# Softmax-denominator reciprocals of the first GAT output stage moved from an SBUF tensor into unused PSUM columns

A Trainium2 kernel in raw Bass, reviewed for correctness before it was run.

## The reference

~~~python
import numpy as np
import jax
import jax.numpy as jnp
def _softmax(x, axis=-1):
    return jax.nn.softmax(x, axis=axis)
def _gelu(x):
    return jax.nn.gelu(x, approximate=True)
def _silu(x):
    return jax.nn.silu(x)
def _sigmoid(x):
    return jax.nn.sigmoid(x)
def _layernorm(x, axis=-1, eps=1e-05):
    m = jnp.mean(x, axis=axis, keepdims=True)
    v = jnp.var(x, axis=axis, keepdims=True)
    return (x - m) / jnp.sqrt(v + eps)
def _scatter_add(tgt, idx, src, axis=0):
    return tgt.at[idx].add(src)
def _segment_sum(src, seg, n):
    return jax.ops.segment_sum(src, seg, n)
kernel_name = 'mk_gnn_preln_d2_gnn_r8_1206c7'
def setup_inputs(seed: int=0):
    np.random.seed(seed)
    _w = jnp.asarray
    def _rec_inputs():
        import jax
        import jax.numpy as jnp
        _gk = jax.random.key(seed)
        x = -0.0003713 + 1 * jax.random.normal(jax.random.fold_in(_gk, 1), (12500, 256), jnp.float32)
        src = jax.random.randint(jax.random.fold_in(_gk, 2), (200000,), 0, 12500, jnp.int32)
        dst = jax.random.randint(jax.random.fold_in(_gk, 3), (200000,), 0, 12500, jnp.int32)
        _o = jnp.argsort(dst, stable=True)
        src = src[_o]
        dst = dst[_o]
        edge_attr_16 = -0.000153872 + 1.00011 * jax.random.normal(jax.random.fold_in(_gk, 12), (200000, 16), jnp.float32)
        edge_attr_4 = 0.0007022 + 0.999661 * jax.random.normal(jax.random.fold_in(_gk, 13), (200000, 4), jnp.float32)
        return (x, src, dst, edge_attr_16, edge_attr_4)
    x, src, dst, edge_attr_16, edge_attr_4 = _rec_inputs()
    def _L0_gnn_setup():
        import jax, jax.numpy as jnp
        import numpy as np
        N, E, C, R, HID = (6250, 62500, 64, 16, 64)
        key = jax.random.key(seed)
        ks = jax.random.split(key, 24)
        g = lambda k, shape, s=1.0: jax.random.normal(k, shape, dtype=jnp.float32) * s
        cs = C ** (-0.5)
        inp = {'h': g(ks[0], (N, 4 * C)), 'edge_index': jax.random.randint(ks[1], (2, E), 0, N), 'edge_sh': g(ks[2], (E, 4)), 'edge_rbf': g(ks[3], (E, R)), 'W_up0': g(ks[4], (C, C), cs), 'W_up1': g(ks[5], (C, C), cs), 'M1': g(ks[6], (R, HID), R ** (-0.5)), 'M2': g(ks[7], (HID, HID), HID ** (-0.5)), 'M3': g(ks[8], (HID, HID), HID ** (-0.5)), 'M4': g(ks[9], (HID, 4 * C), HID ** (-0.5)), 'W_lin0': g(ks[10], (C, C), cs), 'W_lin1': g(ks[11], (C, C), cs), 'Wsc0': g(ks[12], (C, C), cs), 'Wsc1': g(ks[13], (C, C), cs), 'Wc0': g(ks[14], (C, 5)), 'Wc1': g(ks[15], (C, 4)), 'WB0': g(ks[16], (C, C), cs), 'WB1': g(ks[17], (C, C), cs), 'gamma0': jnp.ones((C,), jnp.float32), 'beta0': jnp.zeros((C,), jnp.float32), 'gamma1': jnp.ones((C,), jnp.float32)}
        return inp
    _L0_gnn_all = _L0_gnn_setup()
    _L0_gnn_in = {k: v for k, v in _L0_gnn_all.items() if k in ('W_up0', 'W_up1', 'M1', 'M2', 'M3', 'M4', 'W_lin0', 'W_lin1', 'Wsc0', 'Wsc1', 'Wc0', 'Wc1', 'WB0', 'WB1', 'gamma0', 'beta0', 'gamma1')}
    del _L0_gnn_all
    def _L1_gnn_setup():
        import jax, jax.numpy as jnp
        import numpy as np
        N_NODES = 6250
        N_EDGES = 100000
        IN_FEATS = 256
        OUT_FEATS = 64
        HEADS = 4
        NEG_SLOPE = 0.2
        W_SCALE = 0.05
        def gat_layer(h, src, dst, W, al, ar, b):
            H, F = al.shape
            n = h.shape[0]
            feat = (h @ W).reshape(n, H, F)
            el = jnp.sum(feat * al[None], axis=-1)
            er = jnp.sum(feat * ar[None], axis=-1)
            e = jax.nn.leaky_relu(el[src] + er[dst], NEG_SLOPE)
            m = jax.ops.segment_max(e, dst, num_segments=n)
            ex = jnp.exp(e - m[dst])
            denom = jax.ops.segment_sum(ex, dst, num_segments=n)
            a = ex / denom[dst]
            msg = feat[src] * a[:, :, None]
            out = jax.ops.segment_sum(msg, dst, num_segments=n)
            out = out + b.reshape(1, H, F)
            out = jax.nn.elu(out)
            return out.reshape(n, H * F)
        key = jax.random.key(seed)
        ks = jax.random.split(key, 12)
        h = jax.random.normal(ks[0], (N_NODES, IN_FEATS), dtype=jnp.float32)
        src = jax.random.randint(ks[1], (N_EDGES,), 0, N_NODES, dtype=jnp.int32)
        dst = jax.random.randint(ks[2], (N_EDGES,), 0, N_NODES, dtype=jnp.int32)
        W1 = jax.random.normal(ks[3], (IN_FEATS, HEADS * OUT_FEATS), dtype=jnp.float32) * W_SCALE
        al1 = jax.random.normal(ks[4], (HEADS, OUT_FEATS), dtype=jnp.float32) * W_SCALE
        ar1 = jax.random.normal(ks[5], (HEADS, OUT_FEATS), dtype=jnp.float32) * W_SCALE
        b1 = jnp.zeros((HEADS * OUT_FEATS,), dtype=jnp.float32)
        W2 = jax.random.normal(ks[6], (HEADS * OUT_FEATS, HEADS * OUT_FEATS), dtype=jnp.float32) * W_SCALE
        al2 = jax.random.normal(ks[7], (HEADS, OUT_FEATS), dtype=jnp.float32) * W_SCALE
        ar2 = jax.random.normal(ks[8], (HEADS, OUT_FEATS), dtype=jnp.float32) * W_SCALE
        b2 = jnp.zeros((HEADS * OUT_FEATS,), dtype=jnp.float32)
        return {'h': h, 'src': src, 'dst': dst, 'W1': W1, 'al1': al1, 'ar1': ar1, 'b1': b1, 'W2': W2, 'al2': al2, 'ar2': ar2, 'b2': b2}
    _L1_gnn_all = _L1_gnn_setup()
    _L1_gnn_in = {k: v for k, v in _L1_gnn_all.items() if k in ('W1', 'al1', 'ar1', 'b1', 'W2', 'al2', 'ar2', 'b2')}
    del _L1_gnn_all
    return {'x': x, 'src': src, 'dst': dst, 'edge_attr_16': edge_attr_16, 'edge_attr_4': edge_attr_4, 'L0_gnn_W_up0': _L0_gnn_in['W_up0'], 'L0_gnn_W_up1': _L0_gnn_in['W_up1'], 'L0_gnn_M1': _L0_gnn_in['M1'], 'L0_gnn_M2': _L0_gnn_in['M2'], 'L0_gnn_M3': _L0_gnn_in['M3'], 'L0_gnn_M4': _L0_gnn_in['M4'], 'L0_gnn_W_lin0': _L0_gnn_in['W_lin0'], 'L0_gnn_W_lin1': _L0_gnn_in['W_lin1'], 'L0_gnn_Wsc0': _L0_gnn_in['Wsc0'], 'L0_gnn_Wsc1': _L0_gnn_in['Wsc1'], 'L0_gnn_Wc0': _L0_gnn_in['Wc0'], 'L0_gnn_Wc1': _L0_gnn_in['Wc1'], 'L0_gnn_WB0': _L0_gnn_in['WB0'], 'L0_gnn_WB1': _L0_gnn_in['WB1'], 'L0_gnn_gamma0': _L0_gnn_in['gamma0'], 'L0_gnn_beta0': _L0_gnn_in['beta0'], 'L0_gnn_gamma1': _L0_gnn_in['gamma1'], 'L1_gnn_W1': _L1_gnn_in['W1'], 'L1_gnn_al1': _L1_gnn_in['al1'], 'L1_gnn_ar1': _L1_gnn_in['ar1'], 'L1_gnn_b1': _L1_gnn_in['b1'], 'L1_gnn_W2': _L1_gnn_in['W2'], 'L1_gnn_al2': _L1_gnn_in['al2'], 'L1_gnn_ar2': _L1_gnn_in['ar2'], 'L1_gnn_b2': _L1_gnn_in['b2']}
def reference(x, src, dst, edge_attr_16, edge_attr_4, L0_gnn_W_up0, L0_gnn_W_up1, L0_gnn_M1, L0_gnn_M2, L0_gnn_M3, L0_gnn_M4, L0_gnn_W_lin0, L0_gnn_W_lin1, L0_gnn_Wsc0, L0_gnn_Wsc1, L0_gnn_Wc0, L0_gnn_Wc1, L0_gnn_WB0, L0_gnn_WB1, L0_gnn_gamma0, L0_gnn_beta0, L0_gnn_gamma1, L1_gnn_W1, L1_gnn_al1, L1_gnn_ar1, L1_gnn_b1, L1_gnn_W2, L1_gnn_al2, L1_gnn_ar2, L1_gnn_b2):
    import jax
    import jax.numpy as jnp
    def _L0_gnn_ref(h, edge_index, edge_sh, edge_rbf, W_up0, W_up1, M1, M2, M3, M4, W_lin0, W_lin1, Wsc0, Wsc1, Wc0, Wc1, WB0, WB1, gamma0, beta0, gamma1):
        import jax, jax.numpy as jnp
        import numpy as np
        N, E, C, R, HID = (6250, 62500, 64, 16, 64)
        n = h.shape[0]
        h0 = h[:, :C]
        h1 = h[:, C:].reshape(n, C, 3)
        up0 = h0 @ W_up0
        up1 = jnp.einsum('ncx,cd->ndx', h1, W_up1)
        r = jax.nn.silu(edge_rbf @ M1)
        r = jax.nn.silu(r @ M2)
        r = jax.nn.silu(r @ M3)
        tpw = (r @ M4).reshape(-1, 4, C)
        snd, rcv = (edge_index[0], edge_index[1])
        x0 = up0[snd]
        x1 = up1[snd]
        sh0 = edge_sh[:, 0]
        sh1 = edge_sh[:, 1:]
        inv3 = 1.0 / jnp.sqrt(jnp.float32(3.0))
        m0e = tpw[:, 0] * x0 * sh0[:, None] + tpw[:, 3] * jnp.einsum('ecx,ex->ec', x1, sh1) * inv3
        m1e = tpw[:, 1][:, :, None] * x0[:, :, None] * sh1[:, None, :] + tpw[:, 2][:, :, None] * x1 * sh0[:, None, None]
        msg0 = jax.ops.segment_sum(m0e, rcv, num_segments=n)
        msg1 = jax.ops.segment_sum(m1e, rcv, num_segments=n)
        A0 = msg0 @ W_lin0
        A1 = jnp.einsum('ncx,cd->ndx', msg1, W_lin1)
        sc0 = h0 @ Wsc0
        sc1 = jnp.einsum('ncx,cd->ndx', h1, Wsc1)
        vv = jnp.sum(A1 * A1, -1)
        B0 = Wc0[:, 0] * A0 + Wc0[:, 1] * A0 * A0 + Wc0[:, 2] * vv + Wc0[:, 3] * A0 ** 3 + Wc0[:, 4] * A0 * vv
        B1 = (Wc1[:, 0] + Wc1[:, 1] * A0 + Wc1[:, 2] * A0 * A0 + Wc1[:, 3] * vv)[..., None] * A1
        o0 = B0 @ WB0 + sc0
        o1 = jnp.einsum('ncx,cd->ndx', B1, WB1) + sc1
        eps = jnp.float32(1e-05)
        mu = jnp.mean(o0, 0)
        xc = o0 - mu
        var = jnp.mean(xc * xc, 0)
        n0 = xc * jax.lax.rsqrt(var + eps) * gamma0 + beta0
        nrm1 = jnp.mean(jnp.sum(o1 * o1, -1) / 3.0, 0)
        n1 = o1 * (jax.lax.rsqrt(nrm1 + eps) * gamma1)[None, :, None]
        return jnp.concatenate([n0, n1.reshape(n, 3 * C)], -1)
    def _L1_gnn_ref(h, src, dst, W1, al1, ar1, b1, W2, al2, ar2, b2):
        import jax, jax.numpy as jnp
        import numpy as np
        N_NODES = 6250
        N_EDGES = 100000
        IN_FEATS = 256
        OUT_FEATS = 64
        HEADS = 4
        NEG_SLOPE = 0.2
        W_SCALE = 0.05
        def gat_layer(h, src, dst, W, al, ar, b):
            H, F = al.shape
            n = h.shape[0]
            feat = (h @ W).reshape(n, H, F)
            el = jnp.sum(feat * al[None], axis=-1)
            er = jnp.sum(feat * ar[None], axis=-1)
            e = jax.nn.leaky_relu(el[src] + er[dst], NEG_SLOPE)
            m = jax.ops.segment_max(e, dst, num_segments=n)
            ex = jnp.exp(e - m[dst])
            denom = jax.ops.segment_sum(ex, dst, num_segments=n)
            a = ex / denom[dst]
            msg = feat[src] * a[:, :, None]
            out = jax.ops.segment_sum(msg, dst, num_segments=n)
            out = out + b.reshape(1, H, F)
            out = jax.nn.elu(out)
            return out.reshape(n, H * F)
        h = gat_layer(h, src, dst, W1, al1, ar1, b1)
        h = gat_layer(h, src, dst, W2, al2, ar2, b2)
        return h
    edge_index = jnp.stack([src, dst])
    h = jnp.maximum(_layernorm(x, axis=-1), 0.0)
    x = x + _L0_gnn_ref(h, edge_index, edge_attr_4, edge_attr_16, L0_gnn_W_up0, L0_gnn_W_up1, L0_gnn_M1, L0_gnn_M2, L0_gnn_M3, L0_gnn_M4, L0_gnn_W_lin0, L0_gnn_W_lin1, L0_gnn_Wsc0, L0_gnn_Wsc1, L0_gnn_Wc0, L0_gnn_Wc1, L0_gnn_WB0, L0_gnn_WB1, L0_gnn_gamma0, L0_gnn_beta0, L0_gnn_gamma1)
    h = jnp.maximum(_layernorm(x, axis=-1), 0.0)
    x = x + _L1_gnn_ref(h, src, dst, L1_gnn_W1, L1_gnn_al1, L1_gnn_ar1, L1_gnn_b1, L1_gnn_W2, L1_gnn_al2, L1_gnn_ar2, L1_gnn_b2)
    return x
_drawn_inputs = setup_inputs
def setup_inputs(seed=0):
    import zlib
    import numpy as np
    out = dict(_drawn_inputs(seed))
    spreads = {'L0_gnn_gamma0': (1.0, 0.2),
     'L0_gnn_beta0': (0.0, 0.1),
     'L0_gnn_gamma1': (1.0, 0.2),
     'L1_gnn_b1': (0.0, 0.1),
     'L1_gnn_b2': (0.0, 0.1)}
    factors = {'L1_gnn_al1': 8.0, 'L1_gnn_ar1': 60.555, 'L1_gnn_al2': 64.0, 'L1_gnn_ar2': 196.394}
    for name, (base, spread) in spreads.items():
        noise = np.random.default_rng([zlib.crc32(name.encode()), seed]).standard_normal(out[name].shape)
        drawn = base * np.exp(spread * noise) if base else spread * noise
        out[name] = jnp.asarray(drawn.astype(out[name].dtype))
    for name, factor in factors.items():
        out[name] = (out[name] * factor).astype(out[name].dtype)
    return out
~~~

## The kernel before

This version passed the check below.

Parts that the change does not touch are left out, as marked.

~~~python
from contextlib import ExitStack
import numpy as np
import concourse.bass as bass
from concourse import mybir
F32, I32, BF16 = mybir.dt.float32, mybir.dt.int32, mybir.dt.bfloat16
ALU, ACT = mybir.AluOpType, mybir.ActivationFunctionType
X = mybir.AxisListType.X
P = 128
N, E, C, H, HID, R = 12500, 200000, 64, 4, 64, 16
D = 4 * C
NT = -(-N // P)
NP_ = NT * P
NPAIR = NT // 2
NQUAD = -(-NT // 4)
VALID = N - (NT - 1) * P
HALF = 4 * P
SBT = 32
SB = -(-E // (SBT * P))
T = SB * SBT
EP = T * P
TG = 14
TP = T // TG
CH = EP // P
CE = -(-E // P)
EC = P * CE
LAST = CE - (SB - 1) * SBT
ENDS = [(SB - 2, 0, 16), (SB - 2, 16, SBT)] + [(SB - 1, t, min(t + m, LAST)) for t, m in ((0, 15), (15, 17)) if t < LAST]
FILLED = min(8, CE - (T - 8))
GR = D + 2 * H
FR = D + H
SPARE = 4
BIG = 1.0e30
SKIP = float(1 << 22)
EPS = 1e-5
# ... lines 35 to 58 left out
def program(nc, a, out):
# ... lines 60 to 62 left out
    with top:
# ... lines 64 to 67 left out
        def sb(ctx, name, shape, dt=F32):
            return ctx.enter_context(nc.sbuf_tensor(unique(name), shape, dt))
        def pb(ctx, name, shape, dt=F32):
            return ctx.enter_context(nc.psum_tensor(unique(name), shape, dt))
        def sem(name):
            q.sems.append(nc.alloc_semaphore(name=unique(name)))
            return q.sems[-1]
        def dram(name, shape, dt=F32):
            return nc.dram_tensor(name, shape, dt, kind="Internal").ap()
# ... lines 77 to 84 left out
        q.spare = 4 * P * D
        q.sums1_x = dram("sums1", (EP + 1, GR))
        q.sums1 = q.sums1_x[0:EC, :]
        q.er_start = dram("er_start", (EP, H))
# ... lines 89 to 119 left out
        with ExitStack() as c:
            q.oT = sb(c, "oT", [P, NQUAD, 4, 2 * P])
            q.we = sb(c, "we", [P, 2, GR])
            q.x = [sb(c, f"x{b}", [P, 4, D]) for b in range(3)]
            layer0_update(nc, q)
# ... lines 125 to 130 left out
def head(nc, q):
    a, sb, pb = q.a, q.sb, q.pb
    line = a["dst_line"]
    B, XB, EB = 3, 5, 4
    LAG = 6
# ... lines 136 to 414 left out
def layer0_edges(nc, q):
    a, sb, pb = q.a, q.sb, q.pb
    B = 4
    K = 2 * B
    BOTH = 3
# ... lines 420 to 693 left out
def stitch(nc, q):
    a, sb, pb = q.a, q.sb, q.pb
    CK, W = T // 4, SBT + 1
# ... lines 697 to 892 left out
def chunk_stitch(nc, q, name):
    sb, pb = q.sb, q.pb
    with ExitStack() as c:
        tl, hd = (sb(c, n, [P, GR]) for n in ("tl", "hd"))
        tT = sb(c, "tT", [P, 2, P])
        cb = sb(c, "cb", [P, 2, 1 + P])
# ... lines 899 to 911 left out
        AL, FH, FC = range(3)
        with nc.Block(no_gpsimd_drain=True) as block:
# ... lines 914 to 924 left out
            def _(eng):
# ... lines 926 to 937 left out
                eng.wait_ge(s_cmT, 1)
                eng.tensor_tensor(rows4[:, AL, :], tl[:, D + H:GR], pc[:, H:2 * H], ALU.subtract).then_inc(s_row, 1)
                eng.wait_ge(s_hd, 16)
                n = dv.up(eng.tensor_tensor(mx[:, :], hd[:, D + H:GR], pc[:, 0:H], ALU.max))
                eng.wait_ge(dv.sem, n)
                eng.tensor_tensor(rows4[:, FH, :], hd[:, D + H:GR], mx[:, :], ALU.subtract)
                eng.tensor_tensor(rows4[:, FC, :], pc[:, 0:H], mx[:, :], ALU.subtract).then_inc(s_row, 1)
                eng.wait_ge(s_exp, 1)
# ... lines 946 to 968 left out
            def _(eng):
                eng.wait_ge(s_tl, 16)
                eng.transpose(pm[:H, 0:P], tl[:, D + H:GR], q.ident[:, :]).then_inc(s_max, 1)
                eng.wait_ge(s_cm, 1)
                eng.transpose(pc[:, 0:H], cm[:, 0:P], q.ident[:H, :H])
# ... lines 974 to 1002 left out
def layer0_update(nc, q):
    a, sb, pb = q.a, q.sb, q.pb
    RB = 3
# ... lines 1006 to 1187 left out
                    eng.wait_ge(s_pA, g + 1)
                    eng.activation(a0[b][:, 0:w], pA[b][0][:, 0, 0:w], ACT.Copy)
                    for h in range(2):
                        ins = eng.activation(s4[b][:, h, :, 0:w], pA[b][h][:, :, 0:w], ACT.Square)
                    ins.then_inc(s_sq, 1)
                def results(g):
                    w = width(g)
                    eng.wait_ge(s_pO, g + 1)
                    if g > 0:
                        eng.wait_ge(s_o, g)
                    if g < NQUAD - 1:
                        eng.activation(bb[g % 2][:, 1:4, :], pO[:, 1:4, :], ACT.Square, accum_out=ss[:, g:g + 1])
                    else:
                        for k in range(2):
                            eng.activation(bb[g % 2][half(k), 1:4, 0:lastw(k)], pO[half(k), 1:4, 0:lastw(k)], ACT.Square, accum_out=ss[half(k), g:g + 1])
                    eng.activation(q.oT[:, g, :, 0:w], pO[:, :, 0:w], ACT.Copy).then_inc(s_o, 1)
                for g in range(NQUAD + 2):
                    if g < NQUAD:
                        across(g)
                    if 0 < g <= NQUAD:
                        squares(g - 1)
                    if g > 1:
                        results(g - 2)
                eng.wait_ge(s_stat, 1)
                eng.activation(q.stat[:, 0:1], mv[:, 1:2], ACT.Sqrt, bias=q.eps_c[:, 0:1])
                eng.activation(q.stat[:, 2:3], q.stat[:, 3:4], ACT.Sqrt, scale=1.0 / (3.0 * N), bias=q.eps_c[:, 0:1]).then_inc(s_rt, 1)
def layer0_norm_and_gat_nodes(nc, q):
    a, sb, pb = q.a, q.sb, q.pb
    B = 3
    with ExitStack() as c:
        we, x = q.we, q.x
        bias = sb(c, "bias", [P, GR])
        z = [sb(c, f"z{b}", [P, 4, D]) for b in range(2)]
        st, mv, rs = (sb(c, n, [P, 2, 4, w]) for n, w in (("st", 6), ("mv", 2), ("rs", 1)))
        hT = [sb(c, f"hT{b}", [P, 2, 4 * P]) for b in range(2)]
        f = [sb(c, f"f{b}", [P, 4, GR]) for b in range(2)]
        pN = pb(c, "pN", [P, 2, 4, P])
        pZ = pb(c, "pZ", [P, 2, 4 * P])
        pF = pb(c, "pF", [P, 4, 512])
        s_w = q.sem("n1_w")
        s_in, s_x1 = ([q.sem(f"n1_{n}{b}") for b in range(B)] for n in ("in", "x1"))
        s_tab, s_sc = ([q.sem(f"n1_{n}{b}") for b in range(2)] for n in ("tab", "sc"))
        s_n, s_pN, s_mv, s_rs, s_z, s_pZ, s_h, s_pF, s_f = (q.sem("n1_" + n) for n in ("n", "pN", "mv", "rs", "z", "pZ", "h", "pF", "f"))
        dv = Count(q.sem("n1_dv"))
        size = lambda g: len(tiles_of(g))
        nodes = lambda y, g: y.rearrange("(t p) d -> p t d", p=P)[:, 4 * g:4 * g + size(g), :]
        scattered = lambda g: 16 * sum(size(y) for y in range(g % 2, g + 1, 2))
        times = lambda g, n: g // n + 1
        with nc.Block(no_gpsimd_drain=True) as block:
            @block.sync
            def _(eng):
                def load(g):
                    eng.dma_start(x[g % B][:, 0:size(g), :], nodes(a["x"], g)).then_inc(s_in[g % B], 16)
                eng.dma_start(bias[:, 0:D], a["L1_gnn_b1"].partition_broadcast(P)).then_inc(s_w, 16)
                for g in range(NQUAD + 2):
                    if g < NQUAD:
                        eng.wait_ge(s_mv, g + 1)
                        eng.dma_start(nodes(q.x1_d, g), x[g % B][:, 0:size(g), :]).then_inc(s_x1[g % B], 16)
                    if 0 < g < NQUAD - 2:
                        eng.wait_ge(s_x1[(g + 2) % B], 16 * times(g - 1, B))
                        eng.wait_ge(s_z, g)
                        load(g + 2)
                    if g > 1:
                        y = g - 2
                        eng.wait_ge(s_f, y + 1)
                        eng.dma_start(nodes(q.table1, y), f[y % 2][:, 0:size(y), 0:FR]).then_inc(s_tab[y % 2], 16)
                        eng.dma_start(nodes(q.er_d, y), f[y % 2][:, 0:size(y), FR:GR]).then_inc(s_tab[y % 2], 16)
                for b in range(B):
                    eng.wait_ge(s_x1[b], 16 * times(NQUAD - 1 - b, B))
                for b in range(2):
                    eng.wait_ge(s_tab[b], 32 * times(NQUAD - 1 - b, 2))
            @block.gpsimd
            def _(eng):
                for g in range(NQUAD):
                    eng.wait_ge(s_f, g + 1)
                    for i, t in enumerate(tiles_of(g)):
                        eng.indirect_dma_start(out=q.er_start, out_offset=col(q.first_idx, t), in_=f[g % 2][:, i, FR:GR],
                                               in_offset=None, bounds_check=EP - 1, oob_is_err=False).then_inc(s_sc[g % 2], 16)
                for b in range(2):
                    eng.wait_ge(s_sc[b], scattered(NQUAD - 1 - (NQUAD - 1 - b) % 2))
            @block.vector
            def _(eng):
                eng.memset(bias[:, D:], 0.0)
                def normed(g):
                    b, m = g % 2, size(g) // 2
                    eng.wait_ge(s_pN, g + 1)
                    if g >= B:
                        eng.wait_ge(s_in[g % B], 16 * times(g - B, B))
                    if g > 1:
                        eng.wait_ge(s_z, g - 1)
                    for s in range(m):
                        xs = x[g % B][:, s:2 * m:m, :].rearrange("p k (a c) -> p k a c", c=C)
                        n = dv.up(eng.tensor_tensor(xs, xs, pN[:, s, :, :].rearrange("p a (k c) -> p k a c", c=C), ALU.add))
                    eng.wait_ge(dv.sem, n)
                    for i in range(2 * m):
                        n = dv.up(eng.bn_stats(st[:, b, i, :], x[g % B][:, i, :]))
                    eng.wait_ge(dv.sem, n)
                    for i in range(2 * m):
                        ins = eng.bn_aggr(mv[:, b, i, :], st[:, b, i, :])
                    ins.then_inc(s_mv, 1)
                    eng.wait_ge(s_rs, g + 1)
                    n = dv.up(eng.reciprocal(rs[:, b, 0:2 * m, 0], rs[:, b, 0:2 * m, 0]))
                    eng.wait_ge(dv.sem, n)
                    if g > 1:
                        eng.wait_ge(s_pZ, g - 1)
                    for i in range(2 * m):
                        ins = eng.tensor_scalar(z[b][:, i, :], x[g % B][:, i, :], mv[:, b, i, 0:1], rs[:, b, i, :], ALU.subtract, ALU.mult)
                    ins.then_inc(s_z, 1)
                def results(g):
                    m = size(g)
                    eng.wait_ge(s_pF, g + 1)
                    if g == 0:
                        eng.wait_ge(s_w, 16)
                    if g > 1:
                        eng.wait_ge(s_tab[g % 2], 32 * times(g - 2, 2))
                        eng.wait_ge(s_sc[g % 2], scattered(g - 2))
                    eng.tensor_tensor(f[g % 2][:, 0:m, :], pF[:, 0:m, 0:GR], bc(bias[:, :], 1, [P, m, GR]), ALU.add).then_inc(s_f, 1)
                for g in range(NQUAD + 2):
                    if g < NQUAD:
                        normed(g)
                    if g > 1:
                        results(g - 2)
            @block.tensor
            def _(eng):
                def back(g):
                    eng.wait_ge(s_n, g + 1)
                    if g > 0:
                        eng.wait_ge(s_mv, g)
                    for s in range(size(g) // 2):
                        for pl in range(4):
                            ins = eng.transpose(pN[:, s, pl, :], q.oT[:, g, pl, s * P:(s + 1) * P], q.ident[:, :])
                    ins.then_inc(s_pN, 1)
                def turned(g):
                    eng.wait_ge(s_z, g + 1)
                    if g > 0:
                        eng.wait_ge(s_h, g)
                    for i in range(size(g)):
                        for j in range(2):
                            ins = eng.transpose(pZ[:, j, i * P:(i + 1) * P], z[g % 2][:, i, j * P:(j + 1) * P], q.ident[:, :])
                    ins.then_inc(s_pZ, 1)
                def features(g):
                    eng.wait_ge(s_h, g + 1)
                    if g > 0:
                        eng.wait_ge(s_f, g)
                    for i in range(size(g)):
                        for j in range(2):
                            ins = eng.matmul(pF[:, i, 0:GR], hT[g % 2][:, j, i * P:(i + 1) * P], we[:, j, :], start=j == 0, stop=j == 1)
                    ins.then_inc(s_pF, 1)
                for g in range(NQUAD + 2):
                    if g < NQUAD:
                        back(g)
                    if g > 1:
                        features(g - 2)
                    if 0 < g <= NQUAD:
                        turned(g - 1)
            @block.scalar
            def _(eng):
                def normed(g):
                    w = size(g) // 2 * P
                    o = q.oT[:, g, :, 0:w]
                    eng.activation(o[:, 0, :], o[:, 0, :], ACT.Identity, scale=q.stat[:, 0:1], bias=q.stat[:, 1:2])
                    eng.activation(o[:, 1:4, :], o[:, 1:4, :], ACT.Copy, scale=q.stat[:, 2:3]).then_inc(s_n, 1)
                def root(g):
                    eng.wait_ge(s_mv, g + 1)
                    eng.activation(rs[:, g % 2, 0:size(g), :], mv[:, g % 2, 0:size(g), 1:2], ACT.Sqrt, bias=q.eps_c[:, 0:1]).then_inc(s_rs, 1)
                def relu(g):
                    n = size(g) * P
                    eng.wait_ge(s_pZ, g + 1)
                    if g > 1:
                        eng.wait_ge(s_pF, g - 1)
                    eng.activation(hT[g % 2][:, :, 0:n], pZ[:, :, 0:n], ACT.Relu).then_inc(s_h, 1)
                normed(0)
                for g in range(NQUAD + 2):
                    if g > 1:
                        relu(g - 2)
                    if g + 1 < NQUAD:
                        normed(g + 1)
                    if g < NQUAD:
                        root(g)
def gat_output(nc, q, n):
    a, sb, pb = q.a, q.sb, q.pb
    B, F = 4, 3
    with ExitStack() as c:
        rows = [sb(c, f"rows{b}", [P, 4, GR]) for b in range(B)]
        v = [sb(c, f"v{b}", [P, 4, D]) for b in range(B)]
        XB = n
        ex = [pb(c, f"ex{b}", [P, 4, D]) for b in range(XB)]
        s_row = [q.sem(f"o{n}_row{b}") for b in range(B)]
        s_v, s_ex, s_u = (q.sem(f"o{n}_" + y) for y in ("v", "ex", "u"))
        dv = Count(q.sem(f"o{n}_dv"))
        size = lambda g: len(tiles_of(g))
        nodes = lambda y, g: y.rearrange("(t p) d -> p t d", p=P)[:, 4 * g:4 * g + size(g), :]
        moved = lambda g, m: 16 * sum(size(y) for y in range(g % m, g + 1, m))
        times = lambda g, m: g // m + 1
        if n == 1:
            we = sb(c, "we", [P, 2, GR])
            bias = sb(c, "bias", [P, GR])
            alr, wt = sb(c, "alr", [P, 2, D]), sb(c, "wt", [P, 2, D])
            hT = [sb(c, f"hT{b}", [P, 2, 4 * P]) for b in range(2)]
            f = [sb(c, f"f{b}", [P, 4, GR]) for b in range(F)]
            rd = sb(c, "rd", [P, 2, 4, H])
            pZ = pb(c, "pZ", [P, 2, 4 * P])
            pF = pb(c, "pF", [P, 4, 512])
            s_w, s_we, s_pZ, s_h, s_pF, s_f = (q.sem(f"o{n}_" + y) for y in ("w", "we", "pZ", "h", "pF", "f"))
            s_tab, s_sc = ([q.sem(f"o{n}_{y}{b}") for b in range(F)] for y in ("tab", "sc"))
        else:
            rd = pb(c, "rd", [P, 2, 4, H])
            x1 = [sb(c, f"x1{b}", [P, 4, D]) for b in range(B)]
            s_x1, s_out = ([q.sem(f"o{n}_{y}{b}") for b in range(B)] for y in ("x1", "out"))
        with nc.Block(no_gpsimd_drain=n == 1) as block:
            @block.sync
            def _(eng):
                if n == 1:
                    eng.dma_start(bias[:, 0:D], a["L1_gnn_b2"].partition_broadcast(P)).then_inc(s_w, 16)
                    eng.dma_start(we[:, :, 0:D], a["L1_gnn_W2"].rearrange("(j p) c -> p j c", p=P)).then_inc(s_w, 16)
                    for k, y in enumerate(("al", "ar")):
                        eng.dma_start(alr[:, k, :], a[f"L1_gnn_{y}2"].rearrange("h c -> (h c)").partition_broadcast(P)).then_inc(s_w, 16)
                    for g in range(NQUAD):
                        eng.wait_ge(s_f, g + 1)
                        eng.dma_start(nodes(q.table1, g), f[g % F][:, 0:size(g), 0:FR]).then_inc(s_tab[g % F], 16)
                        eng.dma_start(nodes(q.er_d, g), f[g % F][:, 0:size(g), FR:GR]).then_inc(s_tab[g % F], 16)
                    for b in range(F):
                        eng.wait_ge(s_tab[b], 32 * ((NQUAD - b + F - 1) // F))
                else:
                    for g in range(B):
                        eng.dma_start(x1[g][:, 0:size(g), :], nodes(q.x1_d, g)).then_inc(s_x1[g], 16)
                    for g in range(NQUAD):
                        eng.wait_ge(s_u, g + 1)
                        eng.dma_start(nodes(q.out, g), v[g % B][:, 0:size(g), :]).then_inc(s_out[g % B], 16)
                        if g + B < NQUAD:
                            eng.dma_start(x1[g % B][:, 0:size(g + B), :], nodes(q.x1_d, g + B)).then_inc(s_x1[g % B], 16)
                    for b in range(B):
                        eng.wait_ge(s_out[b], 16 * ((NQUAD - b + B - 1) // B))
            @block.gpsimd
            def _(eng):
                def gather(g):
                    if g >= B:
                        eng.wait_ge(s_v, g - B + 1)
                    for i, t in enumerate(tiles_of(g)):
                        eng.indirect_dma_start(out=rows[g % B][:, i, :], out_offset=None, in_=q.sums1_x,
                                               in_offset=col(q.row_idx, t)).then_inc(s_row[g % B], 16)
                def scatter(g):
                    eng.wait_ge(s_f, g + 1)
                    for i, t in enumerate(tiles_of(g)):
                        eng.indirect_dma_start(out=q.er_start, out_offset=col(q.first_idx, t), in_=f[g % F][:, i, FR:GR],
                                               in_offset=None, bounds_check=EP - 1, oob_is_err=False).then_inc(s_sc[g % F], 16)
                for g in range(3):
                    gather(g)
                for g in range(NQUAD):
                    if g + 3 < NQUAD:
                        gather(g + 3)
                    if n == 1 and g > 1:
                        scatter(g - 2)
                if n == 1:
                    for g in (NQUAD - 2, NQUAD - 1):
                        scatter(g)
                    for g in range(NQUAD - F, NQUAD):
                        eng.wait_ge(s_sc[g % F], moved(g, F))
            @block.vector
            def _(eng):
                def scaled(g):
                    m, r, o = size(g), rows[g % B], v[g % B]
                    w = rd[:, g % 2, 0:m, :]
                    eng.wait_ge(s_row[g % B], moved(g, B))
                    if g > 1:
                        eng.wait_ge(s_v, g - 1)
                    k = dv.up(eng.reciprocal(w, r[:, 0:m, D:D + H]))
                    if n == 1 and g >= B:
                        eng.wait_ge(s_pZ, g - B + 1)
                    if n == 2 and g >= B:
                        eng.wait_ge(s_out[g % B], 16 * times(g - B, B))
                    eng.wait_ge(dv.sem, k)
                    k = dv.up(eng.tensor_tensor(o[:, 0:m, :].rearrange("p t (h c) -> p t h c", c=C), r[:, 0:m, 0:D].rearrange("p t (h c) -> p t h c", c=C),
                                                bc(w, 3, [P, m, H, C]), ALU.mult))
                    return k
                def least(g, k):
                    m, o, e = size(g), v[g % B], ex[g % XB]
                    eng.wait_ge(dv.sem, k)
                    eng.tensor_scalar(e[:, 0:m, :], o[:, 0:m, :], 0.0, None, ALU.min).then_inc(s_v, 1)
                def elu(g):
                    m, o, e = size(g), v[g % B], ex[g % XB]
                    eng.wait_ge(s_ex, g + 1)
                    if n == 1:
                        eng.scalar_tensor_tensor(o[:, 0:m, :], e[:, 0:m, :], -1.0, o[:, 0:m, :], ALU.add, ALU.max).then_inc(s_u, 1)
                    else:
                        k = dv.up(eng.scalar_tensor_tensor(e[:, 0:m, :], e[:, 0:m, :], -1.0, o[:, 0:m, :], ALU.add, ALU.max))
                        eng.wait_ge(s_x1[g % B], 16 * times(g, B))
                        eng.wait_ge(dv.sem, k)
                        eng.tensor_tensor(o[:, 0:m, 0:C], e[:, 0:m, 0:C], x1[g % B][:, 0:m, 0:C], ALU.add)
                        u, y = (z[:, 0:m, C:D].rearrange("p t (c x) -> p t c x", x=3) for z in (o, e))
                        eng.tensor_tensor(u, y, x1[g % B][:, 0:m, C:D].rearrange("p t (x c) -> p t c x", c=C), ALU.add).then_inc(s_u, 1)
                if n == 1:
                    eng.memset(bias[:, D:], 0.0)
                    eng.wait_ge(s_w, 64)
                    for k in range(2):
                        m = dv.up(eng.tensor_tensor(wt[:, :, :], we[:, :, 0:D], bc(alr[:, k, :], 1, [P, 2, D]), ALU.mult))
                        eng.wait_ge(dv.sem, m)
                        eng.tensor_reduce(we[:, :, D + k * H:D + (k + 1) * H],
                                          wt[:, :, :].rearrange("p j (h c) -> p j h c", c=C), X, ALU.add).then_inc(s_we, 1)
                        eng.wait_ge(s_we, k + 1)
                def results(g):
                    m = size(g)
                    eng.wait_ge(s_pF, g + 1)
                    if g >= F:
                        eng.wait_ge(s_tab[g % F], 32 * times(g - F, F))
                        eng.wait_ge(s_sc[g % F], moved(g - F, F))
                    eng.tensor_tensor(f[g % F][:, 0:m, :], pF[:, 0:m, 0:GR], bc(bias[:, :], 1, [P, m, GR]), ALU.add).then_inc(s_f, 1)
                least(0, scaled(0))
                for g in range(NQUAD + 2):
                    if g + 1 < NQUAD:
                        k = scaled(g + 1)
                        if n == 2:
                            least(g + 1, k)
                    if g < NQUAD:
                        elu(g)
                    if n == 1 and g + 1 < NQUAD:
                        eng.wait_ge(s_u, g + 1)
                        least(g + 1, k)
                    if n == 1 and g > 1:
                        results(g - 2)
            @block.scalar
            def _(eng):
                def exps(g):
                    eng.wait_ge(s_v, g + 1)
                    eng.activation(ex[g % XB][:, 0:size(g), :], ex[g % XB][:, 0:size(g), :], ACT.Exp).then_inc(s_ex, 1)
                def across(g):
                    m = size(g) * P
                    eng.wait_ge(s_pZ, g + 1)
                    if g > 1:
                        eng.wait_ge(s_pF, g - 1)
                    eng.activation(hT[g % 2][:, :, 0:m], pZ[:, :, 0:m], ACT.Copy).then_inc(s_h, 1)
                for g in range(NQUAD + 1):
                    if g < NQUAD:
                        exps(g)
                    if n == 1 and 0 < g <= NQUAD:
                        across(g - 1)
            if n == 1:
                @block.tensor
                def _(eng):
                    def turned(g):
                        eng.wait_ge(s_u, g + 1)
                        if g > 0:
                            eng.wait_ge(s_h, g)
                        for i in range(size(g)):
                            for j in range(2):
                                ins = eng.transpose(pZ[:, j, i * P:(i + 1) * P], v[g % B][:, i, j * P:(j + 1) * P], q.ident[:, :])
                        ins.then_inc(s_pZ, 1)
                    def features(g):
                        eng.wait_ge(s_h, g + 1)
                        if g > 0:
                            eng.wait_ge(s_f, g)
                        for i in range(size(g)):
                            for j in range(2):
                                ins = eng.matmul(pF[:, i, 0:GR], hT[g % 2][:, j, i * P:(i + 1) * P], we[:, j, :], start=j == 0, stop=j == 1)
                        ins.then_inc(s_pF, 1)
                    eng.wait_ge(s_we, 2)
                    for g in range(NQUAD + 1):
                        if g > 0:
                            features(g - 1)
                        if g < NQUAD:
                            turned(g)
def gat_edges(nc, q, n):
    a, sb, pb = q.a, q.sb, q.pb
    NQ, B, W = SBT // 4, 3, SBT + 1
    LOOPS = (SB - 2) // B
    SPAN = 224
    SPANS = -(-CE // SPAN)
    with ExitStack() as c:
        held = sb(c, f"held{n}", [P, H, CE])
        ini = sb(c, f"ini{n}", [P, H])
        ix = sb(c, f"ix_g{n}", [P, B, SBT], I32)
        gb = sb(c, f"gb_g{n}", [P, B, SBT, GR])
        ch = gb[:, B - 1, :, :].rearrange("p t f -> p (t f)")[:, 0:CE * H]
        ee, dn = (sb(c, f"{x}{n}", [P, H, W]) for x in ("ee", "dn"))
        fs, mm_, ww = (pb(c, f"{x}{n}", [P, H, W]) for x in ("fs", "mm_", "ww"))
        wv = [pb(c, f"wv{k}_{n}", [P, 4, D]) for k in range(2)]
        same = sb(c, f"same_g{n}", [P, SBT])
        end_masks = [[sb(c, f"end_{y}{x}_{n}", [P, H * (t1 - t0 + 1)], BF16) for y in ("add", "back", "mul")] for x, (_, t0, t1) in enumerate(ENDS)]
        acc = sb(c, f"acc_g{n}", [P, D])
        nm = lambda x: f"{x}_g{n}"
        s_ini, s_ch, s_held, s_none = (q.sem(nm(x)) for x in ("ini", "ch", "held", "none"))
        s_ix = [Signal(q.sem(nm(f"ix{p}")), inc=16) for p in range(B)]
        s_g = [Signal(q.sem(nm(f"g{p}")), per=SBT, inc=16) for p in range(B)]
        s_ge = [q.sem(nm(f"ge{x}")) for x in range(len(ENDS))]
        s_d = Signal(q.sem(nm("d")))
        s_w = Signal(q.sem(nm("w")))
        s_den = Signal(q.sem(nm("den")))
        s_seg = Signal(q.sem(nm("seg")), ahead=1)
        s_sum = Signal(q.sem(nm("sum")), per=NQ, ahead=2)
        s_st = [Signal(q.sem(nm(f"st{p}")), per=NQ, inc=16, ahead=1) for p in range(B)]
        s_dv = q.sem(nm("dv"))
        s_mask = q.sem(nm("mask"))
        out_v = q.sums1.rearrange("(p e) c -> p e c", p=P)
        quads = lambda t0, t1: [slice(t, min(t + 4, t1)) for t in range(t0, t1, 4)]
        summed = lambda x: s_sum.at(SB - 2, 0) + sum(len(quads(t0, t1)) for _, t0, t1 in ENDS[:x])
        line = lambda y, m: y[:, :, :].rearrange("p h t -> p (h t)")[:, 0:H * (m + 1)]
        heads = lambda y, m: line(y, m).rearrange("p (h t) -> p h t", h=H)
        assert SB % B == 1 and B == 3
        with nc.Block(no_gpsimd_drain=True) as block:
            @block.sync
            def _(eng):
                def indices(s, p):
                    eng.dma_start(ix[:, p, :], a["src_chunks"].rearrange("p (s t) -> s p t", t=SBT)[s, :, :]).then_inc(s_ix[p].sem, 16)
                def body(s, i, p, more):
# ... lines 1592 to 1610 left out
                eng.dma_start(q.sums1_x[EC:, 0:D], a[f"L1_gnn_b{n}"].unsqueeze(0).to_broadcast([EP + 1 - EC, D])).then_inc(s_none, 16)
                eng.dma_start(q.sums1_x[EC:EP, D:GR].rearrange("(p r) c -> p r c", p=P), bc(q.unit[:, :], 1, [P, (EP - EC) // P, GR - D])).then_inc(s_none, 16)
                eng.dma_start(q.sums1_x[EP:, D:GR], q.unit[0:1, :]).then_inc(s_none, 16)
                with eng.Fori(0, LOOPS) as i:
                    for p in range(B):
# ... lines 1616 to 1770 left out
def kernel(**inputs):
# ... lines 1772 to 1798 left out
    a = {k: nc.dram_tensor("in_" + k, v.shape, _mybir.dt.from_np(v.dtype), kind="ExternalInput").ap() for k, v in arrays.items()}
    out = nc.dram_tensor("out", (NP_, D), F32, kind="ExternalOutput").ap()
# ... lines 1801 to 1804 left out
~~~

## The change

In `gat_output` with `n == 1`, the reciprocals of the softmax denominators no longer have an SBUF tensor of their own. `rd` becomes a view of columns `GR:GR + 2 * H` of each bank of `pF`, which the feature matmuls leave unused. The normalising multiply then takes one operand from SBUF and one from PSUM, as the `n == 2` stage already does. No additional PSUM bank is needed: `ex`, `pZ` and `pF` already fill all eight.

~~~diff
--- before.py
+++ after.py
@@ -1384,11 +1384,11 @@
             bias = sb(c, "bias", [P, GR])
             alr, wt = sb(c, "alr", [P, 2, D]), sb(c, "wt", [P, 2, D])
             hT = [sb(c, f"hT{b}", [P, 2, 4 * P]) for b in range(2)]
             f = [sb(c, f"f{b}", [P, 4, GR]) for b in range(F)]
-            rd = sb(c, "rd", [P, 2, 4, H])
             pZ = pb(c, "pZ", [P, 2, 4 * P])
             pF = pb(c, "pF", [P, 4, 512])
+            rd = pF[:, :, GR:GR + 2 * H].rearrange("p t (b h) -> p b t h", b=2)
             s_w, s_we, s_pZ, s_h, s_pF, s_f = (q.sem(f"o{n}_" + y) for y in ("w", "we", "pZ", "h", "pF", "f"))
             s_tab, s_sc = ([q.sem(f"o{n}_{y}{b}") for b in range(F)] for y in ("tab", "sc"))
         else:
             rd = pb(c, "rd", [P, 2, 4, H])
~~~

## The check

The check is the build for the chip, then a run in the instruction-level simulator with its race detector on. The run must end, and the outputs must be finite and agree with the reference within bounds. The ways it can end:

A. it passes
B. a data race: two accesses to the same memory (SBUF, PSUM or DRAM) that nothing orders, a PSUM bank conflict among them
C. a semaphore race: a wait that different increments can meet, or an increment or clear that is not ordered with a wait and can change what the wait sees
D. deadlock or hang: instructions wait on each other for ever, whether the build finds the cycle, the simulator stops, or the run times out
E. NaN or inf turns up in an output or on the way
F. wrong values: finite, but they differ from the reference by more than the check allows
G. a read of memory that was never written or still holds another tile's data, or an access out of bounds
H. the build refuses the kernel: no space, an operand or instruction that the hardware rules do not allow, or a check of the builder such as low-precision accumulation
I. the chip stops the program with an error

## The review, before the run

**Layout.** `GR` is 264, so `rd` covers fp32 columns 264 to 271 of each 512-column row of `pF`. Each row is one 2 KiB bank. The matmuls write `pF[:, i, 0:GR]` and `results` reads `pF[:, 0:m, 0:GR]`, so no bytes overlap.

The rearrange `"p t (b h) -> p b t h"` splits 8 into 2 by 4. `rd[:, g % 2, 0:m, :]` is still `[P, m, H]`, which fits `bc(w, 3, ...)`.

**Operand rules.** The reciprocal writes fp32 to PSUM. The multiply has one PSUM input (`w`) and one SBUF input (`r`). Both forms already run for `n == 2`. PSUM use stays at 2 + 2 + 4 = 8 banks.

**Same-engine order on `rd`.** The multiply waits on `dv.sem`. The slot `g % 2` is reused two groups later, after `eng.wait_ge(s_v, g - 1)`. This is safe.

**Written bits.** `start=j == 0` clears the bits of the whole bank but leaves the data. VectorE writes do not touch the bits, and no matmul accumulates into columns 264 to 271. The values should survive on the chip.

**Banks shared with TensorE.** This place deserves the least trust. `rd` used to be private to VectorE. Now each `reciprocal(w, ...)` writes banks 0 to m-1 of `pF`, and the multiply reads them. `features` writes the same banks on all partitions.

The Trainium skill's PSUM page says that two engines on one bank and quadrant at once collide even at disjoint columns, so ordering must go by bank.

VectorE's order in trip g is `scaled(g + 1)`, `elu(g)`, `least(g + 1)`, `results(g - 2)`. TensorE's order is `features(g - 1)`, `turned(g)`.

- `features(k)` waits for `s_h` at k+1 and `s_f` at k. For k ≥ 1, `s_f` at k means `results(k - 1)` is done, at the end of VectorE trip k+1. Everything up to `scaled(k + 2)` is therefore ordered before it.
- VectorE next runs `scaled(k + 3)` in trip k+2. Only the later `results(k)` waits for `s_pF` at k+1.
- The waits in `scaled(k + 3)` are `s_row`, `s_v` at k+2 and `dv.sem` for the reciprocal (both its own), and `s_pZ` at (k+3)-4+1 = k. The last proves only `turned(k - 1)`, which precedes `features(k)` on TensorE. It also comes after the reciprocal is issued.
- The gather behind `s_row` waits only for `s_v`. The earlier `s_ex` wait in `elu(k + 1)` proves `exps(k + 1)`, which also says nothing of `features(k)`.

With k = 1, `results(0)` raises `s_f` to 1. That releases `features(1)`, provided `s_h` is at 2. VectorE goes straight to `scaled(4)`, whose reciprocal and multiply touch `pF` banks 0 to 3. TensorE is then free to issue eight matmuls into those banks.

`features(0)` has no `s_f` wait, so both `scaled(2)` and `scaled(3)` are unordered with it. Every group with k+3 ≤ 24 repeats the pattern.

The old SBUF `rd` made this overlap harmless. The `s_f` and `s_pF` handshakes protect only the feature columns from `features` to `results`.

**Other buffers.** `ex`, `pZ`, `hT`, `v` and `f` keep their waits. The semaphore counts are unchanged, so no new deadlock or semaphore race appears. The arithmetic is unchanged too. `rd` is always written before it is read.

**Residual doubt.** A detector that compares only bytes would see disjoint columns and let this pass. A simulator that treats a cleared bank as unwritten might object to the read of `w`. A bank check fires at the first unordered pair.

Chances: A 14%, B 77%, C 1%, D 1%, E 1%, F 2%, G 2%, H 1%, I 1%.

Forecast: B.

## The result

The version failed with a data race.

~~~text
PsumBankConflict: PSUM bank conflict (core 0): PE WRITE(pF_2) and the earlier DVE READ(pF_2) both use PSUM bank 4, partitions 0-31, and nothing orders them: the earlier instruction is DVE instruction #6968 and engine PE is only synchronized with DVE instructions through #6966. Two engines may not access one 2048-byte PSUM bank within the same 32-partition quadrant at the same time, reads included and whether or not their bytes overlap (here partitions 0-127 on DVE and 0-127 on PE): the bank is one single-ported RAM per partition and the hardware does not arbitrate. On trn2 the NEFF runs to completion and NRT reports TRAINIUM_NC_ERROR_TYPE_PSUM_COLLISION (NRT_EXEC_COMPLETED_WITH_ERR, code 1004), a colliding read can return corrupted data and a colliding Activation or DVE write is mostly dropped; measured for every pairing of a PE write, an Activation read or write and a DVE read or write in one block, clean across quadrants and across banks. Order the two with a semaphore wait, or put them on different banks. (neuron-cc's scheduler fences such pairs, in a pass concourse does not run; Tile serializes the accesses to each PSUM bank.)
Prior Instruction I-17449 : DVE TensorTensor wait:S[o1_dv_1]>=7 out=[dt.float32@v2_1_set:[[1024, 128], [1, 1024]]] in=[dt.float32@rows2_1_set:[[1056, 128], [264, 4], [1, 256]], dt.float32@pF_2_set+264:[[2048, 128], [512, 4], [1, 4], [0, 64]]] op=AluOpType.mult  update:S[o1_dv_1]++1
Current Instruction I-17930 :  PE Matmult wait:S[o1_h_1]>=1 out=[dt.float32@pF_2_set:[[2048, 128], [1, 264]]] in=[dt.float32@we_2_set:[[528, 128], [1, 264]], dt.float32@hT0_3_set:[[1024, 128], [1, 128]]] start_tensor_calc=True stop_tensor_calc=False tile_size=(128, 128) tile_position=(0, 0) 
~~~

## The repair

A later version passed the same check. Against the failing version:

~~~diff
--- before.py
+++ after.py
@@ -1379,21 +1379,21 @@
         nodes = lambda y, g: y.rearrange("(t p) d -> p t d", p=P)[:, 4 * g:4 * g + size(g), :]
         moved = lambda g, m: 16 * sum(size(y) for y in range(g % m, g + 1, m))
         times = lambda g, m: g // m + 1
         if n == 1:
             we = sb(c, "we", [P, 2, GR])
             bias = sb(c, "bias", [P, GR])
             alr, wt = sb(c, "alr", [P, 2, D]), sb(c, "wt", [P, 2, D])
             hT = [sb(c, f"hT{b}", [P, 2, 4 * P]) for b in range(2)]
             f = [sb(c, f"f{b}", [P, 4, GR]) for b in range(F)]
+            rd = sb(c, "rd", [P, 2, 4, H])
             pZ = pb(c, "pZ", [P, 2, 4 * P])
             pF = pb(c, "pF", [P, 4, 512])
-            rd = pF[:, :, GR:GR + 2 * H].rearrange("p t (b h) -> p b t h", b=2)
             s_w, s_we, s_pZ, s_h, s_pF, s_f = (q.sem(f"o{n}_" + y) for y in ("w", "we", "pZ", "h", "pF", "f"))
             s_tab, s_sc = ([q.sem(f"o{n}_{y}{b}") for b in range(F)] for y in ("tab", "sc"))
         else:
             rd = pb(c, "rd", [P, 2, 4, H])
             x1 = [sb(c, f"x1{b}", [P, 4, D]) for b in range(B)]
             s_x1, s_out = ([q.sem(f"o{n}_{y}{b}") for b in range(B)] for y in ("x1", "out"))
         with nc.Block(no_gpsimd_drain=n == 1) as block:
             @block.sync
             def _(eng):
@@ -1451,18 +1451,24 @@
                     eng.wait_ge(s_row[g % B], moved(g, B))
                     if g > 1:
                         eng.wait_ge(s_v, g - 1)
                     k = dv.up(eng.reciprocal(w, r[:, 0:m, D:D + H]))
                     if n == 1 and g >= B:
                         eng.wait_ge(s_pZ, g - B + 1)
                     if n == 2 and g >= B:
                         eng.wait_ge(s_out[g % B], 16 * times(g - B, B))
                     eng.wait_ge(dv.sem, k)
+                    if n == 1:
+                        for i in range(m):
+                            for h in range(H):
+                                hs = slice(h * C, (h + 1) * C)
+                                ins = eng.tensor_scalar(o[:, i, hs], r[:, i, hs], w[:, i, h:h + 1], None, ALU.mult)
+                        return dv.up(ins)
                     k = dv.up(eng.tensor_tensor(o[:, 0:m, :].rearrange("p t (h c) -> p t h c", c=C), r[:, 0:m, 0:D].rearrange("p t (h c) -> p t h c", c=C),
                                                 bc(w, 3, [P, m, H, C]), ALU.mult))
                     return k
                 def least(g, k):
                     m, o, e = size(g), v[g % B], ex[g % XB]
                     eng.wait_ge(dv.sem, k)
                     eng.tensor_scalar(e[:, 0:m, :], o[:, 0:m, :], 0.0, None, ALU.min).then_inc(s_v, 1)
                 def elu(g):
                     m, o, e = size(g), v[g % B], ex[g % XB]
~~~

## Which parts matter

Each of these was run through the same check:

- only the part of the repair at lines 1388 to 1390 (from `pZ = pb(c, "pZ", [P, 2, 4 * P])`) of the failing version: passed the check
- only the part of the repair at lines 1460 to 1460 (from `k = dv.up(eng.tensor_tensor(o[:, 0:m, :].rearrange("p t (h c) -> p t h`) of the failing version: failed with a data race, as before

## Why

**The fault.** The line `rd = pF[:, :, GR:GR + 2 * H].rearrange("p t (b h) -> p b t h", b=2)` places VectorE's reciprocals in columns 264 to 271 of the same four PSUM banks that the feature matmuls write. The bytes are disjoint, but the banks are shared. The handshakes around `pF` were built for the feature columns only: TensorE writes in `features`, VectorE reads in `results`. `scaled` has no wait of its own on `features`, because an SBUF `rd` needed none.

**Which pair the message names.** The DVE instruction reads `rows2` and waits for `o1_dv` at 7. In stage 1 the weight loop takes counts 1 and 2. `scaled(0)` takes 3 and 4, and `scaled(1)` takes 5 and 6. The reciprocal of `scaled(2)` takes 7. The reader is therefore the multiply of `scaled(2)`, whose `rows[g % B]` is `rows2`.

The PE instruction waits for `o1_h` at 1, reads `hT0` and writes columns 0 to 263 at offset 0 of `pF`. It is the first matmul of `features(0)`, into bank 4. The one `ex` tensor of this stage takes banks 0 and 1, `pZ` takes 2 and 3, and `pF` takes 4 to 7.

**Why nothing orders them.**
- `features(0)` waits for `s_h`, and skips `eng.wait_ge(s_f, g)` because `g` is 0.
- `s_h` comes from `across(0)`, which needs `turned(0)`, which needs `elu(0)`.
- On ScalarE `across(0)` follows `exps(1)`, which waits for `least(1)`. TensorE's knowledge of VectorE ends there.
- VectorE's next trip starts with `scaled(2)`: reciprocal, then multiply.

"Only synchronized with DVE instructions through #6966" fits `least(1)` at #6966, with the reciprocal between it and multiply #6968, if the waits carry no numbers of their own.

In the other direction, `scaled(2)` waits only for the gather, for `s_v` at 1 and for its own reciprocal. None of these shows that `features(0)` has finished.

**The repair.** Restoring `rd = sb(c, "rd", [P, 2, 4, H])` and deleting the view is the cure. That part alone passed. VectorE then touches `pF` only in `results`, which waits for `s_pF` before reading and raises `s_f` for the next `features`. The access is gone, so this is a cure and not a silenced check.

The new loop of `tensor_scalar` instructions in `scaled` has nothing to do with the fault. Run alone it failed with a data race as before, because its scalar `w` still came from the `pF` banks.

**Why the second stage is sound.** There `rd = pb(c, "rd", [P, 2, 4, H])` is a tensor of its own placed after the two `ex` tensors, and no tensor block runs. Only VectorE uses that bank.

**Not settled.** The run stopped at its first report. By the code, `scaled(3)` against `features(0)`, and each `scaled(k + 3)` against `features(k)`, are unordered too; none was reported. Keeping `rd` in `pF` with added semaphore waits was not run, and would serialise the two engines where they now overlap. The message does not say why it names the multiply's read and not the reciprocal's earlier write, which by the same count is also unordered.

## On a chip

Yes, where the two accesses coincide in time: the Trainium skill's PSUM page says that a TensorE write and a VectorE access to one bank and quadrant raise a collision error (status 1004) even at disjoint columns, with colliding reads mostly wrong and a colliding VectorE write mostly dropped. Here that could corrupt the reciprocals and the rows scaled by them. How often the two would overlap on a chip is not shown.

## The review in hindsight

The review was right. The step that decided it was to stop at neither the byte layout nor the written bits, both of which come out clean, and to ask who else touches the bank: "`rd` used to be private to VectorE."

It then set out the trip orders of VectorE and TensorE and worked through the waits one by one. It found that "`features(0)` has no `s_f` wait, so both `scaled(2)` and `scaled(3)` are unordered with it." The first of these is the pair the tool reported. Its worked example used k = 1 and `scaled(4)`, a later instance of the same gap.

It also discounted `s_ex` as a path of ordering, rightly: the `s_ex` wait in `elu(k + 1)` proves `exps(k + 1)` and says nothing of `features(k)`.

## What to carry to other kernels

When a scratch operand moves into spare columns of a PSUM tensor, check order by bank and quadrant, not by byte: every access to the scratch must now be ordered against every other engine's accesses to that bank and quadrant. Existing semaphores on the tensor were written for its earlier accesses and may not cover the new ones, so trace the new accesses separately, the first trips included, where guards such as `if g > 0` skip a wait. A sibling stage that keeps the same scratch in a PSUM bank no other engine uses is no precedent for a bank that another engine shares.
